# Patch embedding, state-space token mixing, shared and routed expert feed-forward layers

A Trainium2 kernel in raw Bass, and a series of changes to it. Each change is traced through the code, then its result is given.

The kernel embeds image patches, mixes the 36 patch tokens of each image with a causal convolution over lags 0 to 35, then applies a shared feed-forward layer and sixteen experts that each pick their tokens. Channels 0 to 127 of the convolution live in `u1`/`y1` for all 32 images; the other 64 channels live in `u2`/`y2`, with one half of the images on each half of the partitions. The tensor engine sums lags 0 and 1 of `y1` in the `Y1_BANK` banks and lags 0 to 23 of `y2` in banks 0 and 1, the vector engine adds lags 2 to 23 of `y1`, and the `pool` engine sums lags 24 to 35 in `RA`. The vector engine merges the parts and counts finished pieces on `y_done`; the tensor engine then transposes nine tiles back through banks 4 to 7, and the vector engine adds them to `h`. Order between engines, and between dependent instructions of the vector engine or of `pool`, comes from explicit semaphores.

## The inputs

The reference program's inputs, by name, type and shape:

~~~text
x: float32 [32, 3, 96, 96]
L0_tok_ln1_w: float32 [768]
L0_tok_ln1_b: float32 [768]
L0_tok_W: float32 [768, 192]
L0_tok_b: float32 [192]
L0_tok_ln2_w: float32 [192]
L0_tok_ln2_b: float32 [192]
L0_tok_cls: float32 [1, 192]
L0_tok_pos: float32 [37, 192]
L0_attn_A_re: float32 [192, 64]
L0_attn_A_im: float32 [192, 64]
L0_attn_B_mat: float32 [192, 64]
L0_attn_C_mat: float32 [192, 64]
L0_attn_delta: float32 [192]
L0_ffn_gate_weight: float32 [16, 192]
L0_ffn_Wg: float32 [16, 768, 192]
L0_ffn_Wu: float32 [16, 768, 192]
L0_ffn_Wd: float32 [16, 192, 768]
L0_ffn_Ws_g: float32 [384, 192]
L0_ffn_Ws_u: float32 [384, 192]
L0_ffn_Ws_d: float32 [192, 384]
~~~

## The kernel

This version passes the check below. Parts that the changes do not touch are left out, as marked.

~~~python
from contextlib import ExitStack
import numpy as np
import concourse.bass as bass
from concourse import mybir
F32 = mybir.dt.float32
F32R = mybir.dt.float32r
BF16 = mybir.dt.bfloat16
I32 = mybir.dt.int32
U32 = mybir.dt.uint32
ALU = mybir.AluOpType
ACT = mybir.ActivationFunctionType
P = 128
B, CH, IMG, PATCH = 32, 3, 96, 16
GRID = IMG // PATCH
SP = GRID * GRID
L = SP + 1
D = 192
D2 = D - P
PD = PATCH * PATCH * CH
KC = PD // P
M = B * SP
MT = M // P
N = B * L
NT = -(-N // P)
NLAST = N - (NT - 1) * P
NS = 64
E = 16
CAP = -(-N * 2 // E)
HC = CAP // 2
FE = 4 * D
FT = FE // P
FS = FE // 2
FST = FS // P
EPS = 1e-5
HB = B // 2
HM = HB * SP
LOW, HIGH = 6, 7
EXPS = list(range(LOW)) + [LOW * a for a in range(HIGH)]
SLOT_M = EXPS + [LOW * a for a in range(HIGH)] + [1, 1]
NSLOT = len(SLOT_M)
S_HI, S_SW, S_RE, S_IM = LOW, LOW + HIGH, NSLOT - 2, NSLOT - 1
REP = P // E
BITS = 3
ROUNDS = 10
MAGIC = 1.5 * 2.0 ** 23
TWO_PI = 6.2831850
WG, WU, WK, WD = 0, FE, 2 * FE, 3 * FE
WLEN = 3 * FE + FT * D
SG, SU, SK, SD = 0, FS, 2 * FS, 3 * FS
SLEN = 3 * FS + FST * D
C_ID = 0
C_IOTA = C_ID + P
C_OFF = C_IOTA + CAP
C_SIG = C_OFF + NSLOT
C_BO = C_SIG + 1
C_SCL = C_BO + P
C_TOK = C_SCL + ROUNDS
C_TRI = C_TOK + 4 * NT
C_MAG = C_TRI + P
C_LEN = C_MAG + 1
POOL_FROM = 24
PE_LAGS = 2
IDX_GROUPS = [(0, 2), (2, 4), (4, 6), (6, 8), (8, E)]
UNITS = 18
UNITS_BEFORE = [min(2 * i + 1, UNITS) for i in range(ROUNDS + 1)]
NCOL = 7
def constants():
    f = np.zeros((P, C_LEN), np.float32)
    p = np.arange(P)
    f[:, C_ID:C_ID + P] = np.eye(P)
    f[:, C_IOTA:C_IOTA + CAP] = 1 + np.arange(CAP)
    low = p < NS
    for s in range(NSLOT):
        real = low if s < S_SW else (~low if s < S_RE else np.full(P, s == S_RE))
        f[:, C_OFF + s] = np.where(real, 0.25, 0.0)
    f[:, C_SIG] = np.where(low, 1.0, -1.0)
    f[:, C_BO:C_BO + P] = (p[:, None] % E) == (p[None, :] % E)
    for i in range(ROUNDS):
        f[:, C_SCL + i] = 2.0 ** (BITS * (ROUNDS - 1 - i))
    for t in range(NT):
# ... lines 81 to 92 left out
class Steps:
    def __init__(self, eng, sem):
        self.eng, self.sem, self.n = eng, sem, 0
    def __call__(self, ins):
        ins.then_inc(self.sem, 1)
        self.n += 1
    def settle(self):
        self.eng.wait_ge(self.sem, self.n)
def vit_kernel(nc, xT, xtok, W, lnw, bias_rows, cls, pos0, posm, ssmT, gwT, Wexp, Wsh, cf, ci, out):
    ctx = ExitStack()
    with ctx:
        def sb(name, shape, dt=F32):
            return ctx.enter_context(nc.sbuf_tensor(name, shape, dt))
        def sem(name):
            return ctx.enter_context(nc.semaphore(name))
        x3d = nc.dram_tensor("x3d", [M + 1, D], F32).ap()
# ... lines 109 to 111 left out
        RA = sb("RA", [P, 11840])
# ... lines 113 to 127 left out
        WW = big[:, 0:KC * 2 * D].rearrange("p (c k d) -> p c k d", c=KC, k=2)
# ... lines 129 to 156 left out
        S = sb("S", [P, B, L])
        junk = sb("junk", [P, N], BF16)
        bo = sb("bo", [P, P], BF16)
        T = sb("T", [P, 1], I32)
# ... lines 161 to 173 left out
        R = sb("R", [P, NT, E, NCOL], BF16)
# ... lines 175 to 186 left out
        with ExitStack() as first:
            RB = first.enter_context(nc.sbuf_tensor("RB", [P, 2 * NSLOT * D], F32))
        VA = RB[:, 0:NSLOT * D].rearrange("p (s d) -> p s d", s=NSLOT)
        VB = RB[:, NSLOT * D:2 * NSLOT * D].rearrange("p (s d) -> p s d", s=NSLOT)
# ... lines 191 to 198 left out
        bank = [ctx.enter_context(nc.psum_tensor(f"bank{i}", [P, 512], F32)) for i in range(8)]
# ... lines 200 to 204 left out
        ld_wd = [sem(f"ld_wd{i}") for i in range(2)]
        v_own, p_own = sem("v_own"), sem("p_own")
        names = """pool_const ww wwsum wc dim_done theta_done E_done frac_done sin_done zpow co_done H1_done H2_done
            HV_done bp_done k7 k7sb kT ktsb stats1 rs1 z_done z_used cls_h n2_done h_aff mv2_done rs2 mv3_done rs3 u_done u_done2
            uT uT_out uT_out2 diag_done lag_done yp_done y1pe ycls_done y_done yT yT_used mv4_done rs4 x3_done x3_done2 x3T_ps x3T_out
            x3_st sc_ps sc_out cand_s cnt_s cond_s J_s add_s T_s st_ps st_out R_done tb_ps eq_done a_ps seq_done
            sel_done c_ps pos_done oh_done idx_ps idx_done shg_ps shs_done shu_done shh_done shd_ps base_done base_st cls_st
            xg_T xgT_done hhi_done hlo_done dhi_done dlo_done gu_done silu_done h_done o_done ob_done scat""".split()
        s = {n: sem(n) for n in names}
        gath = [sem("gath0"), sem("gath1")]
        block = ctx.enter_context(nc.Block())
        TG = 3
        NG = MT // TG
        chunks = [(0, 384), (384, 384), (768, 385)]
        batches = [(0, 14), (14, 14), (28, 4)]
        ORDER = [MT] + list(range(MT))
        LAGS = [(0, j) for j in range(PE_LAGS)] + [(1, j) for j in range(POOL_FROM)]
        pieces1, pieces2 = [(0, 11), (11, 11), (22, 10)], [(0, 8), (8, 8)]
        Y1_BANK = [2, 3, 7]
        TB0 = NT * E
        Zb = lambda t: bank[[0, 1, 2, 3, 7, 4, 5, 6, 0][t]][:, 0:D]
        Jb = bank[6][:, 0:1]
        NPOOL = SP - POOL_FROM
        def yp(k, buffer=0):
            a = (buffer * (B + HB) + k * B) * NPOOL
            n = HB if k else B
            return RA[:, a:a + n * NPOOL].rearrange("p (b s) -> p b s", s=NPOOL)
        @block.sync
        def _(sp):
            sp.dma_start(ssm[:, :, :], ssmT).then_inc(ld_ssm, 16)
            sp.dma_start(vec[:, :, :], lnw).then_inc(ld_w, 16)
            sp.dma_start(Wr[:, :, :], W.rearrange("(c p) d -> p c d", p=P)).then_inc(ld_w, 16)
            for i in range(NG):
                c = slice(i * TG * P, (i + 1) * TG * P)
                sp.dma_start(xtok_sb[:, i * TG:(i + 1) * TG, :],
                             xtok[c, :].rearrange("(t p) c -> p t c", p=P)).then_inc(ld_xk[i], 16)
                sp.dma_start(xT_sb[:, :, c], xT[:, :, c]).then_inc(ld_xT[i], 16)
# ... lines 242 to 255 left out
            sp.dma_start(out[:, 0:1, :].rearrange("b o d -> o b d"),
                         base_cls[:, :].unsqueeze(1).to_broadcast([1, B, D])).then_inc(s["cls_st"], 16)
            with sp.Fori(0, E // 2 - 1) as i:
                for k in range(2):
# ... lines 260 to 266 left out
        def _(pool):
# ... lines 268 to 272 left out
            own(g_.memset(T[:, :], 0))
            g_.memset(stok[:, NT - 1, :], -1.0).then_inc(s["pool_const"], 1)
            def inv_std(k, mv, a, b, pp, ready, count, done):
                pool.wait_ge(s[ready], count)
                own(g_.tensor_scalar(rs[0:pp, k, a:b], mv[0:pp, a:b, 1], EPS, None, ALU.add))
                own(g_.tensor_scalar(nm[0:pp, k, a:b], mv[0:pp, a:b, 0], -1.0, None, ALU.mult))
                own.settle()
                own(g_.tensor_tensor(rs[0:pp, k, a:b], rs[0:pp, k, a:b], half[0:pp, a:b], ALU.pow))
                own.settle()
                g_.tensor_tensor(nm[0:pp, k, a:b], nm[0:pp, k, a:b], rs[0:pp, k, a:b],
                                 ALU.mult).then_inc(s[done], 1)
            pool.wait_ge(ld_ssm, 16)
            Are, Aim, Bm, Cm, dl = (ssm[:, i, :] for i in range(5))
            zr, zi = VA[:, S_RE, :], VA[:, S_IM, :]
# ... lines 287 to 290 left out
            own.settle()
            g_.tensor_tensor(c(3), c(3), c(4), ALU.add).then_inc(s["co_done"], 1)
            pool.wait_ge(ld_c, 32)
            inv_std(0, mv1, 0, TG, P, "stats1", TG, "rs1")
            inv_std(2, mv3, MT, MT + 1, 1, "mv3_done", 1, "rs3")
            inv_std(0, mv1, TG, 2 * TG, P, "stats1", 2 * TG, "rs1")
            pool.wait_ge(ld_pos, 16)
            pool.wait_ge(ld_r, 16)
            g_.tensor_tensor(bp[:, :, :], bp[:, :, :], rows[:, 2, :].unsqueeze(1).to_broadcast([P, MT, D]),
                             ALU.add).then_inc(s["bp_done"], 1)
            inv_std(1, mv2, 0, TG, P, "mv2_done", TG, "rs2")
            pool.wait_ge(s["zpow"], 1)
            own(g_.tensor_tensor(c(2), zr, ones[:, 0:1].to_broadcast([P, D]), ALU.subtract))
            own(g_.tensor_tensor(c(6), zi, Aim, ALU.mult))
# ... lines 305 to 310 left out
            g_.tensor_tensor(c(9), c(9), c(7), ALU.subtract).then_inc(s["co_done"], 1)
            inv_std(0, mv1, 2 * TG, 3 * TG, P, "stats1", 3 * TG, "rs1")
            def affine(g):
                a, b = g * TG, (g + 1) * TG
                pool.wait_ge(s["n2_done"], b)
                pool.wait_ge(s["bp_done"], 1)
                own(g_.tensor_tensor(h[:, a:b, :], h[:, a:b, :],
                                     rows[:, 1, :].unsqueeze(1).to_broadcast([P, TG, D]), ALU.mult))
                own.settle()
                g_.tensor_tensor(h[:, a:b, :], h[:, a:b, :], bp[:, a:b, :], ALU.add).then_inc(s["h_aff"], 1)
            def group_std(k, mv, g, ready, extra, done):
                inv_std(k, mv, g * TG, (g + 1) * TG, P, ready, (g + 1) * TG + extra, done)
            affine(0)
            group_std(1, mv2, 1, "mv2_done", 0, "rs2")
            group_std(1, mv2, 2, "mv2_done", 0, "rs2")
            group_std(2, mv3, 0, "mv3_done", 1, "rs3")
            group_std(2, mv3, 1, "mv3_done", 1, "rs3")
            group_std(2, mv3, 2, "mv3_done", 1, "rs3")
            own(g_.tensor_copy(bo[:, :], cst[:, C_BO:C_BO + P]))
            own(g_.tensor_copy(trib[:, :], cst[:, C_TRI:C_TRI + P]))
            own(g_.tensor_copy(idb[:, :], ident))
            own(g_.tensor_copy(
                R[:, :, :, 0:4], cst[:, C_TOK:C_TOK + 4 * NT].rearrange("p (t k) -> p t k", k=4)
                .unsqueeze(2).to_broadcast([P, NT, E, 4])))
            pool.wait_ge(ld_g, 64)
            own(g_.tensor_copy(gw8[:, 0, :, :], gws[:, 0, :].unsqueeze(1).to_broadcast([P, REP, E])))
            g_.tensor_copy(gw8[0:D2, 1, :, :], gws[0:D2, 1, :].unsqueeze(1).to_broadcast([D2, REP, E])
                           ).then_inc(s["pool_const"], 1)
            pool.wait_ge(s["ktsb"], 1)
            pool.wait_ge(s["uT_out"], 5)
            pool.wait_ge(s["uT_out2"], MT - 4)
            for j in range(POOL_FROM, SP):
                w = SP - j
                o = 1 + j % 2 if j > POOL_FROM else 0
                for k, U in enumerate((u1, u2)):
                    nb = HB if k else B
                    own(g_.tensor_tensor(yp(k, o)[:, :, 0:w], U.rearrange("p (b s) -> p b s", s=SP)[:, :, 0:w],
                                         Kt[:, k, j:j + 1].unsqueeze(2).to_broadcast([P, nb, w]), ALU.mult))
                own.settle()
                for k in range(2 if o else 0):
                    y = yp(k)[:, :, j - POOL_FROM:NPOOL]
                    ins = g_.tensor_tensor(y, y, yp(k, o)[:, :, 0:w], ALU.add)
                    if j < SP - 1:
                        own(ins)
                    else:
                        ins.then_inc(s["yp_done"], 1)
            inv_std(3, mv4, MT, MT + 1, 1, "mv4_done", 1, "rs4")
            for g in range(NG):
                group_std(3, mv4, g, "mv4_done", 1, "rs4")
            pool.wait_ge(s["st_out"], 1)
            own(g_.tensor_copy(R[:, :, :, 4], stok[:, :, :]))
            own.settle()
            own(g_.tensor_tensor(sres[:, :, :], stok[:, :, :], R[:, :, :, 4], ALU.subtract))
            own.settle()
            own(g_.tensor_copy(R[:, :, :, 5], sres[:, :, :]))
            own.settle()
            own(g_.tensor_tensor(sres[:, :, :], sres[:, :, :], R[:, :, :, 5], ALU.subtract))
            own.settle()
            g_.tensor_copy(R[:, :, :, 6], sres[:, :, :]).then_inc(s["R_done"], 1)
            for q in range(UNITS // 2):
                c0, n = chunks[q % 3]
                pool.wait_ge(s["shu_done"], q + 1)
                g_.tensor_tensor(hsT[:, q // 3, c0:c0 + n], sg[:, q % 2, 0:n], ug[:, q % 2, 0:n],
                                 ALU.mult).then_inc(s["shh_done"], 1)
            out_rows = out.rearrange("b l d -> (b l) d")
            def row_list(ap):
                return bass.IndirectOffsetOnAxis(ap=ap, axis=0)
            def gather(e):
                for hf in range(2):
                    g_.indirect_dma_start(out=xg[:, e % 2, hf, :], out_offset=None, in_=x3d,
                                          in_offset=row_list(idm[:, e, hf:hf + 1])).then_inc(gath[e % 2], 16)
            def scatter(e):
                pool.wait_ge(s["ob_done"], e + 1)
                if e:
                    pool.wait_ge(s["scat"], 32 * e)
                for hf in range(2):
                    g_.indirect_dma_start(out=out_rows, out_offset=row_list(idn[:, e, hf:hf + 1]),
                                          in_=ob[:, e % 2, hf, :], in_offset=None,
                                          compute_op=ALU.add).then_inc(s["scat"], 16)
            pool.wait_ge(s["x3_st"], 16 * (MT + 1))
            pool.wait_ge(s["idx_done"], 1)
            gather(0)
            gather(1)
            for t in range(MT):
                pool.wait_ge(s["base_done"], t + 1)
                g_.indirect_dma_start(out=out_rows,
                                      out_offset=row_list(csti[:, ROUNDS + t:ROUNDS + t + 1].bitcast(U32)),
                                      in_=base[:, t, :], in_offset=None).then_inc(s["base_st"], 16)
            for e in range(2, E + 3):
                if e < E:
                    pool.wait_ge(s["idx_done"], 1 + sum(e >= a for a, _ in IDX_GROUPS[1:]))
                    pool.wait_ge(s["xg_T"], e - 1)
                    gather(e)
                if e == 3:
                    pool.wait_ge(s["base_st"], 16 * MT)
                    pool.wait_ge(s["cls_st"], 16)
                if e >= 3:
                    scatter(e - 3)
        @block.scalar
        def _(act):
            a_ = nc.scalar.activation
            act.dma_start(cst[:, :], cf).then_inc(ld_c, 16)
            act.dma_start(csti[:, :], ci).then_inc(ld_c, 16)
            act.dma_start(rows[:, :, :], bias_rows.to_broadcast([P, 3, D])).then_inc(ld_r, 16)
            act.dma_start(crow[:, 0, :], cls).then_inc(ld_g, 16)
            act.dma_start(crow[:, 1, :], pos0).then_inc(ld_g, 16)
            act.dma_start(gws[:, 0, :], gwT[0:P, :]).then_inc(ld_g, 16)
            act.dma_start(gws[0:D2, 1, :], gwT[P:D, :]).then_inc(ld_g, 16)
            act.wait_ge(ld_w, 32)
            for c in range(KC):
# ... lines 421 to 429 left out
            act.wait_ge(s["theta_done"], 1)
            a_(VB[:, :, :], VA[:, :, :], ACT.Identity, bias=cst[:, C_MAG:C_MAG + 1]).then_inc(s["theta_done"], 1)
            for i, m in [(i, m) for i, m in enumerate(EXPS) if m]:
                ins = a_(Eb[:, i, :], co[:, 0, :], ACT.Exp, scale=float(m))
# ... lines 434 to 436 left out
            def apply(k, dst, src, t, pp, done):
                a_(dst[0:pp, t, :], src[0:pp, t, :], ACT.Identity, bias=nm[0:pp, k, t:t + 1],
                   scale=rs[0:pp, k, t:t + 1]).then_inc(s[done], 1)
            def apply_group(k, dst, src, g, ready, extra, done):
                act.wait_ge(s[ready], g + 1 + extra)
                for t in range(g * TG, (g + 1) * TG):
                    apply(k, dst, src, t, P, done)
# ... lines 444 to 475 left out
            for n, (k, j) in enumerate(LAGS):
                if n >= 4:
                    act.wait_ge(s["lag_done"], n - 3)
                a_(diag[:, n % 4, :], ident, ACT.Copy, scale=Kt[:, k, j:j + 1]).then_inc(s["diag_done"], 1)
            def evac_x3(i, t):
                act.wait_ge(s["x3T_ps"], i + 1)
                w = P if t < MT else 1
                a_(x3T[:, :, t * P:t * P + w],
                   bank[i % 3][:, 0:2 * P].rearrange("p (k m) -> p k m", k=2)[:, :, 0:w],
                   ACT.Copy).then_inc(s["x3T_out"], 1)
# ... lines 486 to 509 left out
            def gathered(e, k):
                act.wait_ge(s["xg_T"], e + 1)
                a_(xgT[:, k, :, :], bank[4][:, 0:2 * CAP].rearrange("p (k c) -> p k c", k=2),
                   ACT.Copy).then_inc(s["xgT_done"], 1)
            def silu(e, hf):
                act.wait_ge(s["gu_done"], e * 2 + hf + 1)
                a_(sg[:, hf, :], bank[2 * hf][:, 0:3 * CAP], ACT.Silu).then_inc(s["silu_done"], 1)
            def high(e, k, hf, free=None):
                act.wait_ge(s["h_done"], e * 2 + hf + 1)
                if free is not None:
                    act.wait_ge(s["o_done"], free)
                a_(hhi[:, k, 3 * hf:3 * hf + 3, :], hT[:, k, 3 * hf:3 * hf + 3, :],
                   ACT.Copy).then_inc(s["hhi_done"], 1)
            def high_down(k, ready):
                act.wait_ge(ld_wd[k], ready)
                a_(dhi[:, k, :], ring[:, k, WD:WLEN], ACT.Copy).then_inc(s["dhi_done"], 1)
# ... lines 526 to 533 left out
            high(0, 0, 1)
            def step(e, k, ready, free=None, last=False):
                silu(e, 0)
                high(e, k, 0, free)
                high_down(k, ready)
                if not last:
                    gathered(e + 1, 1 - k)
                silu(e, 1)
                high(e, k, 1)
# ... lines 543 to 549 left out
        def _(dve):
# ... lines 551 to 561 left out
            def apply_group(k, g, ready, done):
                dve.wait_ge(s[ready], g + 2)
                for t in range(g * TG, (g + 1) * TG):
                    v.tensor_scalar(u[:, t, :], h[:, t, :], rs[:, k, t:t + 1], nm[:, k, t:t + 1],
                                    ALU.mult, ALU.add).then_inc(s[done], 1)
            def patch_stats(g, a=0, b=TG):
                dve.wait_ge(ld_xk[g], 16)
                for t in range(g * TG + a, g * TG + b):
                    for k in range(2):
                        own(v.bn_stats(st[:, t, 6 * k:6 * k + 6], xtok_sb[:, t, k * PD // 2:(k + 1) * PD // 2]))
                own.settle()
                for t in range(g * TG + a, g * TG + b):
                    v.bn_aggr(mv1[:, t, :], st[:, t, :]).then_inc(s["stats1"], 1)
            def stats(g, mv, ready):
                for t in range(g * TG, (g + 1) * TG):
                    own(v.bn_stats(st1[:, t, :], h[:, t, :]))
                own.settle()
                for t in range(g * TG, (g + 1) * TG):
                    v.bn_aggr(mv[:, t, :], st1[:, t, :]).then_inc(s[ready], 1)
            def embedded(g):
                dve.wait_ge(s["rs1"], g + 1)
                for t in range(g * TG, (g + 1) * TG):
                    dve.wait_ge(s["z_done"], t + 1)
                    v.scalar_tensor_tensor(h[:, t, :], Zb(t), rs[:, 0, t:t + 1], cbias[:, :],
                                           ALU.mult, ALU.add).then_inc(s["z_used"], 1)
                dve.wait_ge(s["z_used"], (g + 1) * TG)
                stats(g, mv2, "mv2_done")
# ... lines 589 to 604 left out
            v.scalar_tensor_tensor(Wc[:, :, :], bank[7][:, 0:D].unsqueeze(1).to_broadcast([P, KC, D]),
                                   -1.0 / PD, WW[:, :, 0, :], ALU.mult, ALU.add).then_inc(s["wc"], 1)
            v.tensor_tensor(cbias[:, :], bank[7][:, D:2 * D], rows[:, 0, :], ALU.add).then_inc(s["wc"], 1)
            dve.wait_ge(ld_g, 64)
            v.tensor_tensor(h[0:1, MT, :], crow[:, 0, :], crow[:, 1, :], ALU.add).then_inc(s["cls_h"], 1)
            dve.wait_ge(s["cls_h"], 1)
            own(v.bn_stats(st1[0:1, MT, :], h[0:1, MT, :]))
# ... lines 612 to 632 left out
            H1, H2 = VB[:, 0:HIGH, :], VB[:, HIGH:2 * HIGH, :]
            for d in (slice(0, D2), slice(D2, D)):
                w = d.stop - d.start
                own(v.tensor_tensor(H1[:, :, d], VA[:, S_HI:S_HI + HIGH, d],
                                    co[:, 10:11, d].to_broadcast([P, HIGH, w]), ALU.mult))
                own(v.tensor_tensor(H2[:, :, d], VA[:, S_SW:S_SW + HIGH, d],
                                    co[:, 11:12, d].to_broadcast([P, HIGH, w]), ALU.mult))
                own.settle()
                v.tensor_tensor(H1[:, :, d], H1[:, :, d], H2[:, :, d], ALU.add).then_inc(s["HV_done"], 1)
            embedded(1)
            embedded(2)
            tokens(0)
            tokens(1)
            tokens(2)
            dve.wait_ge(s["ktsb"], 1)
            dve.wait_ge(s["uT_out"], 1)
            Y1 = y1.rearrange("p (b s) -> p b s", s=SP)
            Y2 = y2.rearrange("p (b s) -> p b s", s=SP)
            U1 = u1.rearrange("p (b s) -> p b s", s=SP)
            own(v.tensor_scalar(Y1, Kt[:, 0:1, 1:L].to_broadcast([P, B, SP]), ucls[:, 0:1], None, ALU.mult))
            own(v.tensor_scalar(clsk[:, :], Kt[:, 1, 1:L], ucls[:, 1:2], None, ALU.mult))
            v.tensor_tensor(ycls[:, :], ucls[:, :], Kt[:, :, 0], ALU.mult).then_inc(s["ycls_done"], 1)
            apply_group(2, 2, "rs3", "u_done2")
            for i in range(5, MT + 1):
                dve.wait_ge(s["uT"], i + 1)
                ps, lo = bank[4 + i % 3], ORDER[i] * P
                last = v.tensor_copy(u1[:, lo:lo + P], ps[:, 0:P])
                n1 = min(max(HM - lo, 0), P)
                if n1:
                    last = v.tensor_copy(u2[0:D2, lo:lo + n1], ps[0:D2, P:P + n1])
                if n1 < P:
                    last = v.tensor_copy(u2[D2:P, lo + n1 - HM:lo + P - HM], ps[D2:P, P + n1:2 * P])
                last.then_inc(s["uT_out2"], 1)
            dve.wait_ge(s["uT_out"], 5)
            dve.wait_ge(s["uT_out2"], MT - 4)
            for j in range(PE_LAGS, POOL_FROM):
                own.settle()
                own(v.scalar_tensor_tensor(Y1[:, :, j:SP], U1[:, :, 0:SP - j], Kt[:, 0, j:j + 1], Y1[:, :, j:SP],
                                           ALU.mult, ALU.add))
            dve.wait_ge(s["yp_done"], 2)
            own.settle()
            own(v.tensor_tensor(Y1[:, :, POOL_FROM:SP], Y1[:, :, POOL_FROM:SP], yp(0), ALU.add))
            own.settle()
            dve.wait_ge(s["lag_done"], PE_LAGS)
            for q, (b0, nb) in enumerate(pieces1):
                v.tensor_tensor(Y1[:, b0:b0 + nb, :], Y1[:, b0:b0 + nb, :],
                                bank[Y1_BANK[q]][:, 0:nb * SP].rearrange("p (b s) -> p b s", s=SP),
                                ALU.add).then_inc(s["y_done"], 1)
            dve.wait_ge(s["lag_done"], len(LAGS))
            for q, (b0, nb) in enumerate(pieces2):
                own(v.tensor_tensor(Y2[:, b0:b0 + nb, :], clsk[:, :].unsqueeze(1).to_broadcast([P, nb, SP]),
                                    bank[q][:, 0:nb * SP].rearrange("p (b s) -> p b s", s=SP), ALU.add))
            own.settle()
            for q, (b0, nb) in enumerate(pieces2):
                v.tensor_tensor(Y2[:, b0:b0 + nb, POOL_FROM:SP], Y2[:, b0:b0 + nb, POOL_FROM:SP],
                                yp(1)[:, b0:b0 + nb, :], ALU.add).then_inc(s["y_done"], 1)
            def add_y(t, i):
                pp = 1 if t == MT else P
                dve.wait_ge(s["yT"], i + 1)
                v.tensor_tensor(h[0:pp, t, :], h[0:pp, t, :], bank[4 + i % 4][0:pp, 0:D],
                                ALU.add).then_inc(s["yT_used"], 1)
            add_y(MT, 0)
            dve.wait_ge(s["yT_used"], 1)
            own(v.bn_stats(st1[0:1, MT, :], h[0:1, MT, :]))
            own.settle()
            v.bn_aggr(mv4[0:1, MT, :], st1[0:1, MT, :]).then_inc(s["mv4_done"], 1)
            for g in range(NG):
                for t in range(g * TG, (g + 1) * TG):
                    add_y(t, t + 1)
                dve.wait_ge(s["yT_used"], (g + 1) * TG + 1)
                stats(g, mv4, "mv4_done")
            apply_group(3, 1, "rs4", "x3_done2")
            apply_group(3, 2, "rs4", "x3_done2")
            Sf = S[:, :, :].rearrange("p b l -> p (b l)")
            dve.wait_ge(s["sc_out"], 4)
            dve.wait_ge(s["pool_const"], 2)
            v.tensor_tensor(cand[:, :], T[:, :], csti[:, 0:1], ALU.bitwise_or).then_inc(s["cand_s"], 1)
            for i in range(ROUNDS):
# ... lines 711 to 713 left out
                dve.wait_ge(s["cnt_s"], i + 1)
                v.tensor_scalar(cond[:, :], cnt[:, :], float(CAP), None, ALU.is_ge).then_inc(s["cond_s"], 1)
                dve.wait_ge(s["J_s"], i + 1)
                v.tensor_scalar(addb[:, :], Jb, -1.0, cst[:, C_SCL + i:C_SCL + i + 1], ALU.add,
# ... lines 718 to 723 left out
            def base_add(t):
                dve.wait_ge(s["shd_ps"], t + 1)
                pp = 1 if t == MT else P
                o = base_cls[:, :] if t == MT else base[:, t, :]
                v.tensor_tensor(o, h[0:pp, t, :], bank[4 + 3 * (t % 2)][0:pp, 0:D],
                                ALU.add).then_inc(s["base_done"], 1)
            dve.wait_ge(s["st_out"], 1)
            dve.wait_ge(s["tb_ps"], 1)
# ... lines 732 to 738 left out
            dve.wait_ge(s["seq_done"], 1)
            v.tensor_tensor(flat(selb), flat(selb), flat(gtb), ALU.add).then_inc(s["sel_done"], 1)
            base_add(0)
            dve.wait_ge(s["c_ps"], 1)
            v.tensor_tensor(flat(postok), bank[5][:, 0:NT * E], flat(selb), ALU.mult).then_inc(s["pos_done"], 1)
            dve.wait_ge(s["pos_done"], 1)
            def choice(e):
                v.tensor_tensor(onehot[:, e, :, :],
                                cst[:, C_IOTA:C_IOTA + CAP].unsqueeze(1).to_broadcast([P, NT, CAP]),
                                postok[:, :, e:e + 1].to_broadcast([P, NT, CAP]),
                                ALU.is_equal).then_inc(s["oh_done"], 1)
            def read_idx(g):
# ... lines 751 to 759 left out
                own.settle()
                v.tensor_tensor(scs[:, a:b, :], sc1[:, a:b, :], f(6), ALU.add).then_inc(s["idx_done"], 1)
                dve.wait_ge(s["idx_done"], g + 1)
            choice(0)
# ... lines 764 to 777 left out
            def hidden(e, k, hf):
                dve.wait_ge(s["silu_done"], e * 2 + hf + 1)
                v.tensor_tensor(hT[:, k, 3 * hf:3 * hf + 3, :].rearrange("p f c -> p (f c)"), sg[:, hf, :],
                                bank[2 * hf + 1][:, 0:3 * CAP], ALU.mult).then_inc(s["h_done"], 1)
            def outputs(e, k):
                dve.wait_ge(s["o_done"], e + 1)
                v.tensor_tensor(ob[:, k, :, :], bank[5][0:HC, 0:2 * D].rearrange("p (h d) -> p h d", h=2),
                                scs[:, bass.ds(e, 1), :].rearrange("p o h -> p (o h)").unsqueeze(2)
                                .to_broadcast([HC, 2, D]), ALU.mult).then_inc(s["ob_done"], 1)
            def low(e, k, hf):
                dve.wait_ge(s["hhi_done"], e * 2 + hf + 1)
                f = slice(3 * hf, 3 * hf + 3)
                v.tensor_tensor(hlo[:, k, f, :], hT[:, k, f, :], hhi[:, k, f, :].bitcast(F32),
                                ALU.subtract).then_inc(s["hlo_done"], 1)
            def low_down(e, k):
                dve.wait_ge(s["dhi_done"], e + 1)
                v.tensor_tensor(dlo[:, k, :], ring[:, k, WD:WLEN], dhi[:, k, :].bitcast(F32),
                                ALU.subtract).then_inc(s["dlo_done"], 1)
            def step(e, k, choices=(), scat=None, group=None):
                hidden(e, k, 0)
                for c in choices[:1]:
# ... lines 799 to 830 left out
        def _(pe):
            t_ = nc.tensor
            def both_halves(o, src, idt):
                t_.transpose(o, src[:, D2:D], idt)
                return t_.transpose(o[0:D2, :], src[:, P:D], idt)
            pe.wait_ge(s["pool_const"], 1)
            for c in range(KC):
                pe.wait_ge(s["ww"], c + 1)
# ... lines 839 to 850 left out
            for d in range(D):
                b_, o = divmod(d, 64)
                if d in (0, D2):
                    pe.wait_ge(s["HV_done"], 1 + d // D2)
                if o == 0:
                    pe.wait_ge(s["z_used"], b_ + 2)
# ... lines 857 to 860 left out
            def ready(name, i, n):
                if i < n:
                    pe.wait_ge(s[name], i + 1)
                else:
                    pe.wait_ge(s[name + "2"], i - n + 1)
            def u_channels(i):
# ... lines 867 to 873 left out
                if t < MT:
                    t_.transpose(ps[:, 0:P], u[:, t, 0:P], ident)
                    if t * P < HM and (t + 1) * P > HM:
                        both_halves(ps[:, P:2 * P], u[:, t, :], ident).then_inc(s["uT"], 1)
                    elif t * P < HM:
                        t_.transpose(ps[0:D2, P:2 * P], u[:, t, P:D], ident).then_inc(s["uT"], 1)
                    else:
                        t_.transpose(ps[:, P:2 * P], u[:, t, D2:D], ident).then_inc(s["uT"], 1)
                else:
                    t_.transpose(ps[:, 0:1], u[0:1, MT, 0:P], ident[0:1, 0:1])
                    both_halves(ps[:, 1:2], u[0:1, MT, :], ident[0:1, 0:1]).then_inc(s["uT"], 1)
            pe.wait_ge(s["k7sb"], 3)
            pe.wait_ge(ld_c, 32)
# ... lines 887 to 891 left out
            mm.then_inc(s["kT"], 1)
            pe.wait_ge(s["z_used"], MT)
            for i in range(MT + 1):
                u_channels(i)
            pe.wait_ge(s["uT_out"], 5)
            pe.wait_ge(s["uT_out2"], MT - 4)
            pe.wait_ge(s["z_used"], MT)
            U = [u1.rearrange("p (b s) -> p b s", s=SP), u2.rearrange("p (b s) -> p b s", s=SP)]
            for n, (k, j) in enumerate(LAGS):
                pe.wait_ge(s["diag_done"], n + 1)
                for q, (b0, nb) in enumerate(pieces2 if k else pieces1):
                    o = bank[q if k else Y1_BANK[q]][:, 0:nb * SP].rearrange("p (b s) -> p b s", s=SP)
                    mm = t_.matmul(o[:, :, j:SP], diag[:, n % 4, :], U[k][:, b0:b0 + nb, 0:SP - j],
                                   start=(j == 0), stop=(j == (POOL_FROM if k else PE_LAGS) - 1))
                mm.then_inc(s["lag_done"], 1)
            pe.wait_ge(s["ycls_done"], 1)
            t_.transpose(bank[4][0:1, 0:P], ycls[:, 0:1], ident)
            t_.transpose(bank[4][0:1, P:D], ycls[0:D2, 1:2], ident[0:D2, 0:D2]).then_inc(s["yT"], 1)
            pe.wait_ge(s["y_done"], len(pieces1) + len(pieces2))
            for t in range(MT):
                i = t + 1
                ps = bank[4 + i % 4]
                if i >= 4:
                    pe.wait_ge(s["yT_used"], i - 3)
                t_.transpose(ps[:, 0:P], y1[:, t * P:(t + 1) * P], ident)
                lo, hi = t * P, (t + 1) * P
                if hi <= HM:
                    mm = t_.transpose(ps[:, P:D], y2[0:D2, lo:hi], ident[0:D2, 0:D2])
                elif lo >= HM:
                    mm = t_.transpose(ps[:, P:D], y2[D2:P, lo - HM:hi - HM], ident[D2:P, D2:P])
                else:
                    n1 = HM - lo
                    t_.transpose(ps[0:n1, P:D], y2[0:D2, lo:HM], ident[0:D2, 0:D2])
                    mm = t_.matmul(ps[n1:P, P:D], y2[D2:P, 0:P - n1], ident[D2:P, D2:P], start=True, stop=True)
                mm.then_inc(s["yT"], 1)
            def x3_channels(i):
                t = ORDER[i]
                ready("x3_done", i, 1 + TG)
                ps = bank[i % 3]
                if i >= 3:
                    pe.wait_ge(s["x3T_out"], i - 2)
                pp = P if t < MT else 1
                t_.transpose(ps[:, 0:pp], u[0:pp, t, 0:P], ident[0:pp, 0:pp])
                both_halves(ps[:, P:P + pp], u[0:pp, t, :], ident[0:pp, 0:pp]).then_inc(s["x3T_ps"], 1)
            g0 = gw8[:, 0, :, :].rearrange("p r e -> p (r e)")
            g1 = gw8[0:D2, 1, :, :].rearrange("p r e -> p (r e)")
            def scores(c, o):
                t_.matmul(o, g0, x3T[:, 0, c], start=True, stop=False)
                t_.matmul(o, g1, x3T[0:D2, 1, c], start=False, stop=True).then_inc(s["sc_ps"], 1)
            for i in range(MT + 1):
                x3_channels(i)
            pe.wait_ge(s["pool_const"], 2)
            pe.wait_ge(s["yT_used"], MT + 1)
            for q, (b0, nb) in enumerate(batches):
                pe.wait_ge(s["x3T_out"], 1 + -(-(b0 + nb) * SP // P))
                scores(slice(b0 * SP, (b0 + nb) * SP), bank[3 + q][:, 0:nb * SP])
            scores(slice(M, M + 1), bank[7][:, 0:1])
# ... lines 949 to 954 left out
            def unit(i):
                q, up = i // 2, i % 2
                f, (c0, n) = q // 3, chunks[q % 3]
                if q >= 2 and not up:
                    pe.wait_ge(s["shu_done"], q - 1)
                o, c = bank[2 * up + q % 2][:, 0:n], slice(c0, c0 + n)
                a, k = (SU if up else SG) + f * P, SK + f * P
                half_ = slice(D2, P) if up else slice(0, D2)
                t_.matmul(o, wsh[:, a:a + P], x3T[:, 0, c], start=True, stop=False)
                t_.matmul(o, wsh[half_, k:k + P], x3T[half_, 1, c], start=False, stop=True).then_inc(s["shg_ps"], 1)
            pe.wait_ge(ld_sh, 16)
            unit(0)
            for i in range(ROUNDS):
                pe.wait_ge(s["cond_s"], i + 1)
                t_.matmul(Jb, bo[:, :], cond[:, :], start=True, stop=True).then_inc(s["J_s"], 1)
                for j in range(UNITS_BEFORE[i], UNITS_BEFORE[i + 1]):
                    unit(j)
            pe.wait_ge(s["st_out"], 1)
            pe.wait_ge(s["T_s"], ROUNDS)
            t_.transpose(bank[7][:, TB0:TB0 + E], T[0:E, 0:1].bitcast(F32).to_broadcast([E, P]),
                         ident[0:E, 0:E]).then_inc(s["tb_ps"], 1)
            def running(o, x, last):
                xf = x[:, :, :].rearrange("p t e -> p (t e)")
                t_.matmul(o, trib[:, :], xf, start=True, stop=False)
                for t in range(NT - 1):
                    t_.matmul(o[:, (t + 1) * E:], oneb[:, :], x[:, t:t + 1, :].to_broadcast([P, NT - 1 - t, E]),
                              start=False, stop=False, skip_group_check=True)
                return t_.matmul(o, idb[:, :], xf, start=False, stop=last)
# ... lines 983 to 1004 left out
            def base_product(t):
                n = P if t < MT else 1
                ps = bank[4 + 3 * (t % 2)]
                if t >= 2:
                    pe.wait_ge(s["base_done"], t - 1)
                for f in range(FST):
                    mm = t_.matmul(ps[0:n, 0:D], hsT[:, f, t * P:t * P + n], wsh[:, SD + f * D:SD + (f + 1) * D],
                                   start=(f == 0), stop=(f == FST - 1))
                mm.then_inc(s["shd_ps"], 1)
# ... lines 1014 to 1032 left out
            def xpose(k, gathered):
                pe.wait_ge(gath[k], gathered)
                for hf in range(2):
                    c = hf * HC
                    t_.transpose(bank[4][:, c:c + HC], xg[:, k, hf, 0:P], ident[0:HC, 0:HC])
                    mm = both_halves(bank[4][:, CAP + c:CAP + c + HC], xg[:, k, hf, :], ident[0:HC, 0:HC])
                mm.then_inc(s["xg_T"], 1)
            def gate_up(k, hf):
                G, U = bank[2 * hf], bank[2 * hf + 1]
# ... lines 1042 to 1057 left out
            def down(k, e1):
                pe.wait_ge(s["dlo_done"], e1)
                pe.wait_ge(s["hlo_done"], e1 * 2)
                for hf in range(2):
                    o, c = bank[5][0:HC, hf * D:(hf + 1) * D], slice(hf * HC, (hf + 1) * HC)
                    for f in range(FT):
                        w = slice(f * D, (f + 1) * D)
                        t_.matmul(o, hhi[:, k, f, c], dhi[:, k, w], start=(f == 0), stop=False)
                        t_.matmul(o, hhi[:, k, f, c], dlo[:, k, w], start=False, stop=False)
                        mm = t_.matmul(o, hlo[:, k, f, c], dhi[:, k, w], start=False, stop=(f == FT - 1))
                mm.then_inc(s["o_done"], 1)
# ... lines 1069 to 1116 left out
_IN = ["xT", "xtok", "W", "lnw", "bias_rows", "cls", "pos0", "posm", "ssmT", "gwT", "Wexp", "Wsh", "cf", "ci"]
def kernel(**inputs):
# ... lines 1119 to 1123 left out
    def by_feature(w, n):
        t = np.swapaxes(w, -1, -2)
        return t[..., 0:P, :], t[..., P:D, :]
    def packed(wg, wu, wd, tiles):
        g0, g1 = by_feature(wg, 0)
        u0, u1 = by_feature(wu, 0)
        d = np.swapaxes(wd, -1, -2)
        d = d.reshape(d.shape[:-2] + (tiles, P, D))
        d = np.moveaxis(d, -3, -2).reshape(d.shape[:-3] + (P, tiles * D))
        return np.concatenate([g0, u0, np.concatenate([g1, u1], -2), d], -1)
# ... lines 1134 to 1154 left out
    for name in _IN:
        arr = np.ascontiguousarray(data[name])
        arrays[f"in_{name}"] = arr
        args.append(nc.dram_tensor(f"in_{name}", arr.shape, mybir.dt.from_np(arr.dtype), kind="ExternalInput").ap())
    args.append(nc.dram_tensor("out_0", (B, L, D), F32, kind="ExternalOutput").ap())
# ... lines 1160 to 1163 left out
~~~

## The check

Each version is built for the chip and then run in the instruction-level simulator with its race detector on. The run must end, and the outputs must be finite and agree with the reference within bounds. A version can fail by a data race (a PSUM bank conflict among them), a semaphore race, a deadlock, NaN or inf, wrong values, a read of memory that it has not written, or a refusal by the build. The simulator fills memory that was never written with NaN and refuses most reads of bytes that still belong to an earlier tile.

## Change 1, to the kernel above

~~~diff
--- before.py
+++ after.py
@@ -59,6 +59,7 @@
 C_MAG = C_TRI + P
 C_LEN = C_MAG + 1
 POOL_FROM = 24
+SPLIT = 13
 PE_LAGS = 2
 IDX_GROUPS = [(0, 2), (2, 4), (4, 6), (6, 8), (8, E)]
 UNITS = 18
@@ -648,6 +649,8 @@
             dve.wait_ge(s["uT_out"], 1)
             Y1 = y1.rearrange("p (b s) -> p b s", s=SP)
             Y2 = y2.rearrange("p (b s) -> p b s", s=SP)
+            YB = RA[:, 3 * (B + HB) * NPOOL:3 * (B + HB) * NPOOL + B * (SP - SPLIT)].rearrange(
+                "p (b s) -> p b s", b=B)
             U1 = u1.rearrange("p (b s) -> p b s", s=SP)
             own(v.tensor_scalar(Y1, Kt[:, 0:1, 1:L].to_broadcast([P, B, SP]), ucls[:, 0:1], None, ALU.mult))
             own(v.tensor_scalar(clsk[:, :], Kt[:, 1, 1:L], ucls[:, 1:2], None, ALU.mult))
@@ -665,27 +668,35 @@
                 last.then_inc(s["uT_out2"], 1)
             dve.wait_ge(s["uT_out"], 5)
             dve.wait_ge(s["uT_out2"], MT - 4)
-            for j in range(PE_LAGS, POOL_FROM):
-                own.settle()
-                own(v.scalar_tensor_tensor(Y1[:, :, j:SP], U1[:, :, 0:SP - j], Kt[:, 0, j:j + 1], Y1[:, :, j:SP],
-                                           ALU.mult, ALU.add))
+            own.settle()
+            for i in range(SPLIT - PE_LAGS):
+                for j, y, o in ((PE_LAGS + i, Y1, 0), (SPLIT + i, YB, SPLIT)):
+                    if j >= POOL_FROM:
+                        continue
+                    if i:
+                        dve.wait_ge(v_own, own.n - 1)
+                    if j == SPLIT:
+                        own(v.tensor_scalar(YB, U1[:, :, 0:SP - j], Kt[:, 0, j:j + 1], None, ALU.mult))
+                    else:
+                        own(v.scalar_tensor_tensor(y[:, :, j - o:], U1[:, :, 0:SP - j], Kt[:, 0, j:j + 1],
+                                                   y[:, :, j - o:], ALU.mult, ALU.add))
+            own.settle()
+            own(v.tensor_tensor(Y1[:, :, SPLIT:SP], Y1[:, :, SPLIT:SP], YB, ALU.add))
+            dve.wait_ge(s["lag_done"], len(LAGS))
+            for q, (b0, nb) in enumerate(pieces2):
+                own(v.tensor_tensor(Y2[:, b0:b0 + nb, :], clsk[:, :].unsqueeze(1).to_broadcast([P, nb, SP]),
+                                    bank[q][:, 0:nb * SP].rearrange("p (b s) -> p b s", s=SP), ALU.add))
             dve.wait_ge(s["yp_done"], 2)
             own.settle()
+            for q, (b0, nb) in enumerate(pieces2):
+                v.tensor_tensor(Y2[:, b0:b0 + nb, POOL_FROM:SP], Y2[:, b0:b0 + nb, POOL_FROM:SP],
+                                yp(1)[:, b0:b0 + nb, :], ALU.add).then_inc(s["y_done"], 1)
             own(v.tensor_tensor(Y1[:, :, POOL_FROM:SP], Y1[:, :, POOL_FROM:SP], yp(0), ALU.add))
             own.settle()
-            dve.wait_ge(s["lag_done"], PE_LAGS)
             for q, (b0, nb) in enumerate(pieces1):
                 v.tensor_tensor(Y1[:, b0:b0 + nb, :], Y1[:, b0:b0 + nb, :],
                                 bank[Y1_BANK[q]][:, 0:nb * SP].rearrange("p (b s) -> p b s", s=SP),
                                 ALU.add).then_inc(s["y_done"], 1)
-            dve.wait_ge(s["lag_done"], len(LAGS))
-            for q, (b0, nb) in enumerate(pieces2):
-                own(v.tensor_tensor(Y2[:, b0:b0 + nb, :], clsk[:, :].unsqueeze(1).to_broadcast([P, nb, SP]),
-                                    bank[q][:, 0:nb * SP].rearrange("p (b s) -> p b s", s=SP), ALU.add))
-            own.settle()
-            for q, (b0, nb) in enumerate(pieces2):
-                v.tensor_tensor(Y2[:, b0:b0 + nb, POOL_FROM:SP], Y2[:, b0:b0 + nb, POOL_FROM:SP],
-                                yp(1)[:, b0:b0 + nb, :], ALU.add).then_inc(s["y_done"], 1)
             def add_y(t, i):
                 pp = 1 if t == MT else P
                 dve.wait_ge(s["yT"], i + 1)
@@ -907,8 +918,8 @@
             pe.wait_ge(s["ycls_done"], 1)
             t_.transpose(bank[4][0:1, 0:P], ycls[:, 0:1], ident)
             t_.transpose(bank[4][0:1, P:D], ycls[0:D2, 1:2], ident[0:D2, 0:D2]).then_inc(s["yT"], 1)
-            pe.wait_ge(s["y_done"], len(pieces1) + len(pieces2))
             for t in range(MT):
+                pe.wait_ge(s["y_done"], len(pieces2) + 1 + sum((t + 1) * P > (b0 + nb) * SP for b0, nb in pieces1))
                 i = t + 1
                 ps = bank[4 + i % 4]
                 if i >= 4:
~~~

The change splits the vector engine's lag chain between `Y1` and a second accumulator `YB` in `RA`, finishes `Y2` before `Y1`, and makes the tensor engine wait on `y_done` per tile. Two things are to be checked: whether each `v_own` wait covers the last write of the accumulator used next, and whether each bank in `Y1_BANK` has been read before a `y1`/`y2` transpose overwrites it.

`SPLIT - PE_LAGS` is 11, so the loop issues 22 instructions: `Y1` lags 2 to 12 alternating with `YB` lags 13 to 23. From i = 1 on, just before each issue, `own.n` counts every `own` instruction so far, the last being one on the other accumulator. `dve.wait_ge(v_own, own.n - 1)` leaves out only that one and includes the previous write of the accumulator used next. `own.settle()` covers the first pair and the final sum. `YB` starts at column 1728 of `RA`, where the three `yp` buffers of 576 columns end. This place holds.

`y_done` rises by two for `Y2`, then by one for each entry of `pieces1`, which read banks 2, 3 and 7 in that order. The read of bank 7 gives count 5.

At t = 2, i is 3, so the transposes write `bank[4 + i % 4]`, bank 7. The wait there is 2 + 1 + 0 = 3, since 384 does not exceed 396. Of these three banks, count 3 covers the read of bank 2 alone. The tensor engine's write and the vector engine's read of bank 7 are unordered, which the Trainium skill (PSUM — Partial Sum Buffer) describes as a bank collision.

Verdict: it fails with a data race.

Result: the version failed with a data race.

~~~text
PsumBankConflict: PSUM bank conflict (core 0): PE WRITE(bank7) and the earlier DVE READ(bank7) both use PSUM bank 7, partitions 0-31, and nothing orders them: the earlier instruction is DVE instruction #146 and engine PE is only synchronized with DVE instructions through #144. Two engines may not access one 2048-byte PSUM bank within the same 32-partition quadrant at the same time, reads included and whether or not their bytes overlap (here partitions 0-127 on DVE and 0-127 on PE): the bank is one single-ported RAM per partition and the hardware does not arbitrate. On trn2 the NEFF runs to completion and NRT reports TRAINIUM_NC_ERROR_TYPE_PSUM_COLLISION (NRT_EXEC_COMPLETED_WITH_ERR, code 1004), a colliding read can return corrupted data and a colliding Activation or DVE write is mostly dropped; measured for every pairing of a PE write, an Activation read or write and a DVE read or write in one block, clean across quadrants and across banks. Order the two with a semaphore wait, or put them on different banks. (neuron-cc's scheduler fences such pairs, in a pass concourse does not run; Tile serializes the accesses to each PSUM bank.)
[cut]
~~~

## Change 2, to the kernel above

~~~diff
--- before.py
+++ after.py
@@ -907,8 +907,8 @@
             pe.wait_ge(s["ycls_done"], 1)
             t_.transpose(bank[4][0:1, 0:P], ycls[:, 0:1], ident)
             t_.transpose(bank[4][0:1, P:D], ycls[0:D2, 1:2], ident[0:D2, 0:D2]).then_inc(s["yT"], 1)
-            pe.wait_ge(s["y_done"], len(pieces1) + len(pieces2))
             for t in range(MT):
+                pe.wait_ge(s["y_done"], len(pieces2) + 1 + sum((t + 1) * P > (b0 + nb) * SP for b0, nb in pieces1))
                 i = t + 1
                 ps = bank[4 + i % 4]
                 if i >= 4:
~~~

The change replaces the tensor engine's single wait for all `y_done` increments with a wait inside the tile loop whose count depends on the tile. Two things are to be checked: whether the count awaited for each tile implies that the `y1` and `y2` columns it transposes are final, and whether every `Y1_BANK` bank has been read before a tile's transposes write to it.

On the vector engine the `pieces1` loop comes first and raises `y_done` to 1, 2 and 3. Only then come `dve.wait_ge(s["lag_done"], len(LAGS))`, the two writes `own(v.tensor_tensor(Y2[:, b0:b0 + nb, :], ...`, which count on the engine's own semaphore, and the two `yp(1)` additions, which give counts 4 and 5. The piece ends are 396, 792 and 1152, so the tensor engine awaits 3 for t = 0 to 2, 4 for t = 3 to 5 and 5 for t = 6 to 8.

At t = 0, count 3 makes all of `y1` final. The same tile also transposes `y2[0:D2, lo:hi]`, columns 0 to 127. The first `Y2` write covers columns 0 to 287 and lies after the third increment, so count 3 says nothing about it. The term `len(pieces2) + 1` fits an order in which `Y2` is counted first, and here it is counted last.

For the banks, count 3 follows the reads of 2, 3 and 7, so bank 7 is free when t = 2 writes it. That place holds. The `y2` transpose at t = 0 still reads columns that the vector engine may be writing or has not yet written.

Verdict: it fails with a data race.

Result: the version failed with a data race.

~~~text
RaceCondition: Single-core race (core 0)
READ(conv) without proper synchronization with prior op WRITE(conv) which is DVE instruction #142, but this READ is only synchronized with DVE instructions through #141.
Prior Instruction I-1234 : DVE TensorTensor wait:S[lag_done]>=26 out=[dt.float32@conv_set+2880:[[3456, 128], [1, 288]]] in=[dt.float32@clsk_set:[[36, 128], [0, 8], [1, 36]], dt.float32@bank0_set:[[512, 128], [1, 288]]] op=AluOpType.add  update:S[v_own]++1
Current Instruction I-2084 :  PE Matmult out=[dt.float32@bank5_set+128:[[512, 128], [1, 64]]] in=[dt.float32@cst_set:[[606, 64], [1, 64]], dt.float32@conv_set+2880:[[3456, 64], [1, 128]]] start_tensor_calc=True stop_tensor_calc=True is_transpose=True tile_size=(64, 128) tile_position=(0, 0)  update:S[yT]++1
~~~

## Change 3, to the kernel above

~~~diff
--- before.py
+++ after.py
@@ -59,6 +59,7 @@
 C_MAG = C_TRI + P
 C_LEN = C_MAG + 1
 POOL_FROM = 24
+SPLIT = 13
 PE_LAGS = 2
 IDX_GROUPS = [(0, 2), (2, 4), (4, 6), (6, 8), (8, E)]
 UNITS = 18
@@ -220,7 +221,7 @@
         ORDER = [MT] + list(range(MT))
         LAGS = [(0, j) for j in range(PE_LAGS)] + [(1, j) for j in range(POOL_FROM)]
         pieces1, pieces2 = [(0, 11), (11, 11), (22, 10)], [(0, 8), (8, 8)]
-        Y1_BANK = [2, 3, 7]
+        Y1_BANK = [7, 2, 3]
         TB0 = NT * E
         Zb = lambda t: bank[[0, 1, 2, 3, 7, 4, 5, 6, 0][t]][:, 0:D]
         Jb = bank[6][:, 0:1]
@@ -354,6 +355,16 @@
                         own(ins)
                     else:
                         ins.then_inc(s["yp_done"], 1)
+            own(g_.tensor_copy(bo[:, :], cst[:, C_BO:C_BO + P]))
+            own(g_.tensor_copy(trib[:, :], cst[:, C_TRI:C_TRI + P]))
+            own(g_.tensor_copy(idb[:, :], ident))
+            own(g_.tensor_copy(
+                R[:, :, :, 0:4], cst[:, C_TOK:C_TOK + 4 * NT].rearrange("p (t k) -> p t k", k=4)
+                .unsqueeze(2).to_broadcast([P, NT, E, 4])))
+            pool.wait_ge(ld_g, 64)
+            own(g_.tensor_copy(gw8[:, 0, :, :], gws[:, 0, :].unsqueeze(1).to_broadcast([P, REP, E])))
+            g_.tensor_copy(gw8[0:D2, 1, :, :], gws[0:D2, 1, :].unsqueeze(1).to_broadcast([D2, REP, E])
+                           ).then_inc(s["pool_const"], 1)
             inv_std(3, mv4, MT, MT + 1, 1, "mv4_done", 1, "rs4")
             for g in range(NG):
                 group_std(3, mv4, g, "mv4_done", 1, "rs4")
@@ -648,6 +659,8 @@
             dve.wait_ge(s["uT_out"], 1)
             Y1 = y1.rearrange("p (b s) -> p b s", s=SP)
             Y2 = y2.rearrange("p (b s) -> p b s", s=SP)
+            YB = RA[:, 3 * (B + HB) * NPOOL:3 * (B + HB) * NPOOL + B * (SP - SPLIT)].rearrange(
+                "p (b s) -> p b s", b=B)
             U1 = u1.rearrange("p (b s) -> p b s", s=SP)
             own(v.tensor_scalar(Y1, Kt[:, 0:1, 1:L].to_broadcast([P, B, SP]), ucls[:, 0:1], None, ALU.mult))
             own(v.tensor_scalar(clsk[:, :], Kt[:, 1, 1:L], ucls[:, 1:2], None, ALU.mult))
@@ -665,27 +678,35 @@
                 last.then_inc(s["uT_out2"], 1)
             dve.wait_ge(s["uT_out"], 5)
             dve.wait_ge(s["uT_out2"], MT - 4)
-            for j in range(PE_LAGS, POOL_FROM):
-                own.settle()
-                own(v.scalar_tensor_tensor(Y1[:, :, j:SP], U1[:, :, 0:SP - j], Kt[:, 0, j:j + 1], Y1[:, :, j:SP],
-                                           ALU.mult, ALU.add))
+            own.settle()
+            for i in range(SPLIT - PE_LAGS):
+                for j, y, o in ((PE_LAGS + i, Y1, 0), (SPLIT + i, YB, SPLIT)):
+                    if j >= POOL_FROM:
+                        continue
+                    if i:
+                        dve.wait_ge(v_own, own.n - 1)
+                    if j == SPLIT:
+                        own(v.tensor_scalar(YB, U1[:, :, 0:SP - j], Kt[:, 0, j:j + 1], None, ALU.mult))
+                    else:
+                        own(v.scalar_tensor_tensor(y[:, :, j - o:], U1[:, :, 0:SP - j], Kt[:, 0, j:j + 1],
+                                                   y[:, :, j - o:], ALU.mult, ALU.add))
+            own.settle()
+            own(v.tensor_tensor(Y1[:, :, SPLIT:SP], Y1[:, :, SPLIT:SP], YB, ALU.add))
+            dve.wait_ge(s["lag_done"], len(LAGS))
+            for q, (b0, nb) in enumerate(pieces2):
+                own(v.tensor_tensor(Y2[:, b0:b0 + nb, :], clsk[:, :].unsqueeze(1).to_broadcast([P, nb, SP]),
+                                    bank[q][:, 0:nb * SP].rearrange("p (b s) -> p b s", s=SP), ALU.add))
             dve.wait_ge(s["yp_done"], 2)
             own.settle()
+            for q, (b0, nb) in enumerate(pieces2):
+                v.tensor_tensor(Y2[:, b0:b0 + nb, POOL_FROM:SP], Y2[:, b0:b0 + nb, POOL_FROM:SP],
+                                yp(1)[:, b0:b0 + nb, :], ALU.add).then_inc(s["y_done"], 1)
             own(v.tensor_tensor(Y1[:, :, POOL_FROM:SP], Y1[:, :, POOL_FROM:SP], yp(0), ALU.add))
             own.settle()
-            dve.wait_ge(s["lag_done"], PE_LAGS)
             for q, (b0, nb) in enumerate(pieces1):
                 v.tensor_tensor(Y1[:, b0:b0 + nb, :], Y1[:, b0:b0 + nb, :],
                                 bank[Y1_BANK[q]][:, 0:nb * SP].rearrange("p (b s) -> p b s", s=SP),
                                 ALU.add).then_inc(s["y_done"], 1)
-            dve.wait_ge(s["lag_done"], len(LAGS))
-            for q, (b0, nb) in enumerate(pieces2):
-                own(v.tensor_tensor(Y2[:, b0:b0 + nb, :], clsk[:, :].unsqueeze(1).to_broadcast([P, nb, SP]),
-                                    bank[q][:, 0:nb * SP].rearrange("p (b s) -> p b s", s=SP), ALU.add))
-            own.settle()
-            for q, (b0, nb) in enumerate(pieces2):
-                v.tensor_tensor(Y2[:, b0:b0 + nb, POOL_FROM:SP], Y2[:, b0:b0 + nb, POOL_FROM:SP],
-                                yp(1)[:, b0:b0 + nb, :], ALU.add).then_inc(s["y_done"], 1)
             def add_y(t, i):
                 pp = 1 if t == MT else P
                 dve.wait_ge(s["yT"], i + 1)
@@ -907,8 +928,8 @@
             pe.wait_ge(s["ycls_done"], 1)
             t_.transpose(bank[4][0:1, 0:P], ycls[:, 0:1], ident)
             t_.transpose(bank[4][0:1, P:D], ycls[0:D2, 1:2], ident[0:D2, 0:D2]).then_inc(s["yT"], 1)
-            pe.wait_ge(s["y_done"], len(pieces1) + len(pieces2))
             for t in range(MT):
+                pe.wait_ge(s["y_done"], len(pieces2) + 1 + sum((t + 1) * P > (b0 + nb) * SP for b0, nb in pieces1))
                 i = t + 1
                 ps = bank[4 + i % 4]
                 if i >= 4:
~~~

The change splits the lag chain over `Y1` and `YB`, finishes `Y2` first, reorders `Y1_BANK`, awaits `y_done` per tile, and adds a second copy of the constant setup after the lag loop on `pool`. Two things are to be checked: whether bank 7 has been read before a tile's transpose overwrites it, and whether readers of `gw8` released by `pool_const` are ordered after its last write.

With `Y1_BANK = [7, 2, 3]` the lag matmuls put the first of `pieces1`, 396 columns, in bank 7. `y_done` rises twice for `Y2`, then once per piece, so count 3 follows the read of bank 7. The tensor engine awaits 3 for t = 0 to 2, 4 for t = 3 to 5 and 5 after that. These counts make `Y2` and `y1` columns below 396, 792 and 1152 final, against tile ends of 384, 768 and 1152. Among the transposes of `y1` and `y2`, bank 7 is first written at t = 2, under count 3, and banks 2 and 3 are never touched.

`pool_const` reaches 1 at the `stok` memset, 2 after the first setup and 3 after the second, so the wait for 2 alone does not cover the second writes of `gw8`. But `scores` follows all ten `x3_channels`, the last of which awaits `x3_done2` at 6. The vector engine gives that after `rs4` reaches 4, and `pool` issues all four `rs4` increments behind the second setup. The Trainium skill (GPSIMD Engine Reference) states that each core finishes its share of an instruction before the next, and that completion needs all eight cores. `rs4` at 4 therefore implies the last `gw8` write, and the matmuls on `bo`, `trib` and `idb` come after `scores`.

Verdict: it passes the check.

Result: the version passed the check.

## Change 4, on top of change 3

~~~diff
--- before.py
+++ after.py
@@ -327,16 +327,6 @@
             group_std(2, mv3, 0, "mv3_done", 1, "rs3")
             group_std(2, mv3, 1, "mv3_done", 1, "rs3")
             group_std(2, mv3, 2, "mv3_done", 1, "rs3")
-            own(g_.tensor_copy(bo[:, :], cst[:, C_BO:C_BO + P]))
-            own(g_.tensor_copy(trib[:, :], cst[:, C_TRI:C_TRI + P]))
-            own(g_.tensor_copy(idb[:, :], ident))
-            own(g_.tensor_copy(
-                R[:, :, :, 0:4], cst[:, C_TOK:C_TOK + 4 * NT].rearrange("p (t k) -> p t k", k=4)
-                .unsqueeze(2).to_broadcast([P, NT, E, 4])))
-            pool.wait_ge(ld_g, 64)
-            own(g_.tensor_copy(gw8[:, 0, :, :], gws[:, 0, :].unsqueeze(1).to_broadcast([P, REP, E])))
-            g_.tensor_copy(gw8[0:D2, 1, :, :], gws[0:D2, 1, :].unsqueeze(1).to_broadcast([D2, REP, E])
-                           ).then_inc(s["pool_const"], 1)
             pool.wait_ge(s["ktsb"], 1)
             pool.wait_ge(s["uT_out"], 5)
             pool.wait_ge(s["uT_out2"], MT - 4)
@@ -707,6 +697,14 @@
                 v.tensor_tensor(Y1[:, b0:b0 + nb, :], Y1[:, b0:b0 + nb, :],
                                 bank[Y1_BANK[q]][:, 0:nb * SP].rearrange("p (b s) -> p b s", s=SP),
                                 ALU.add).then_inc(s["y_done"], 1)
+            dve.wait_ge(s["lag_done"], len(LAGS))
+            for q, (b0, nb) in enumerate(pieces2):
+                own(v.tensor_tensor(Y2[:, b0:b0 + nb, :], clsk[:, :].unsqueeze(1).to_broadcast([P, nb, SP]),
+                                    bank[q][:, 0:nb * SP].rearrange("p (b s) -> p b s", s=SP), ALU.add))
+            own.settle()
+            for q, (b0, nb) in enumerate(pieces2):
+                v.tensor_tensor(Y2[:, b0:b0 + nb, POOL_FROM:SP], Y2[:, b0:b0 + nb, POOL_FROM:SP],
+                                yp(1)[:, b0:b0 + nb, :], ALU.add).then_inc(s["y_done"], 1)
             def add_y(t, i):
                 pp = 1 if t == MT else P
                 dve.wait_ge(s["yT"], i + 1)
~~~

The change removes the earlier of two constant-setup blocks on `pool` and adds, after the `Y1` pieces, a block that computes `Y2` again and increments `y_done`. Two things are to be checked: whether the remaining setup reaches the `pool_const` count before each reader of its constants proceeds, and whether no write to `Y2` can overlap the tensor engine's transposes of `y2`.

The `stok` memset takes `pool_const` to 1, and the last copy of the remaining setup, `gw8[0:D2, 1, :, :]`, takes it to 2. `pool` reaches that setup after its lag loop and needs `ld_g` at 64, from four loads of 16. `scores` reads `gw8` behind `pe.wait_ge(s["pool_const"], 2)`, and the matmuls on `bo`, `trib` and `idb` stand later in the tensor engine's program. With one setup left, count 2 can only come from it, so this place holds.

`y_done` now rises to 2 for `Y2`, to 5 for the `pieces1` loop, and to 7 for the added block. That block's first write, `own(v.tensor_tensor(Y2[:, b0:b0 + nb, :], ...`, overwrites columns 0 to 287 of `y2` again. Its `lag_done` wait was already met earlier in the same program, and it waits for nothing that the transposes signal.

The tensor engine awaits 3 at t = 0 and never more than 5. At count 3 it transposes `y2[0:D2, lo:hi]`, columns 0 to 127, while the overwrite, behind count 5, may land before, during or after that read. Until the `yp(1)` additions are repeated, positions 24 to 35 of each image also lack the lags from `pool`.

Verdict: it fails with a data race.

Result: the version failed with a data race.

~~~text
RaceCondition: Single-core race (core 0)
READ(conv) without proper synchronization with prior op WRITE(conv) which is DVE instruction #147, but this READ is only synchronized with DVE instructions through #144.
Prior Instruction I-1239 : DVE TensorTensor wait:S[lag_done]>=26 out=[dt.float32@conv_set+2880:[[3456, 128], [1, 288]]] in=[dt.float32@clsk_set:[[36, 128], [0, 8], [1, 36]], dt.float32@bank0_set:[[512, 128], [1, 288]]] op=AluOpType.add  update:S[v_own]++1
Current Instruction I-2089 :  PE Matmult out=[dt.float32@bank5_set+128:[[512, 128], [1, 64]]] in=[dt.float32@cst_set:[[606, 64], [1, 64]], dt.float32@conv_set+2880:[[3456, 64], [1, 128]]] start_tensor_calc=True stop_tensor_calc=True is_transpose=True tile_size=(64, 128) tile_position=(0, 0)  update:S[yT]++1
~~~
